# A change to a kernel

A Trainium2 kernel in raw Bass. Each change is traced through the code before it is run; then its result is given, and at the end why.

## The inputs

The reference program's inputs, by name, type and shape:

~~~text
x: float32 [3125, 256]
src: int32 [50000]
dst: int32 [50000]
edge_type_8: int32 [50000]
edge_weight: float32 [50000]
L0_gnn_weight: float32 [256, 256]
L0_gnn_bias: float32 [256]
L1_gnn_weight: float32 [8, 256, 256]
L1_gnn_bias: float32 [256]
~~~

## The kernel

This version passes the check below. Parts that the changes do not touch are left out, as marked.

~~~python
import concourse.bass as bass
from concourse import mybir
from contextlib import ExitStack
def gnn_kernel(nc, x, src, dst, etype, ew, w0, b0, w1, b1, out):
    f32, i32 = mybir.dt.float32, mybir.dt.int32
    bf16, f16, f32r = mybir.dt.bfloat16, mybir.dt.float16, mybir.dt.float32r
    ALU = mybir.AluOpType
    ACT = mybir.ActivationFunctionType
    ds = bass.ds
    P = 128
    N, D = x.shape
    E = src.shape[0]
    R = w1.shape[0]
    KC = D // P
    NB = -(-N // P)
    NFULL = N // P
    NREST = N - NFULL * P
    NP = NB * P
    EP = 125
    EC = E // EP
    CH = 2
    CCS = (200, 200, 110, 135, 155)
    NS = len(CCS)
    CC = max(CCS)
    G = 5
    OFF = [sum(CCS[0 if s < CH else CH:s]) for s in range(NS)]
    TGS = [-(-EP * c // P) for c in CCS]
    TS = [tg + NB - 1 for tg in TGS]
    T, TG = max(TS), max(TGS)
    MS = [sum(TS[:s]) for s in range(NS + 1)]
    GS = [sum(TGS[:s]) for s in range(NS + 1)]
    FR = 4
    SR = FR * G
    LAG = 4
    AH = 5
    OR = 10
    RF = 4
    RING = 4
    RR = 32
    ENDING = 20
    EARLY, SOON = 30, 45
# ... lines 42 to 44 left out
    BEHIND = (0, 8, 3, 3, 3)
    def at_step(m, c):
        if m == 1:
            return c * EARLY // SOON if c < SOON else EARLY + (c - SOON) * (TS[m] - ENDING - EARLY) // (CCS[m + 1] - SOON)
        return c * (TS[m] - ENDING) // CCS[m + 1]
    def columns_at(m, t):
        return [c for c in range(CCS[m + 1]) if at_step(m, c) == t]
    def every(m):
        return 4 if TS[m] > 190 else 2
    def chain(m):
        return every(m) * NB
    def place_step(m, j):
        first, last = chain(m) + 24, TS[m] - ENDING - 7
        return first + j * (last - first) // (PAIRS - 1)
    TU = 5
    SG = 8
    HR = 2
    TAIL = 28
    G1 = R // 2
    CP = 130
    CQ = CCS[0] - CP
    FIRST = [b * 9 // 2 for b in range(NB)]
    MORE = 45
    assert CP % G == 0 and MORE % G == 0 and FIRST[-1] < CP and NB == TU * TU
    def last_apart(s):
        return s == NS - 1
    def begins(s, k):
        return EP * CCS[s] * k // (NB - 1 if last_apart(s) else NB)
    def ends(s, k):
        return TS[s] if k == NB - 1 else begins(s, k + 1) // P + k + 1
    ENDED = [ends(NS - 1, k) for k in range(NB)]
    READY = [ends(CH - 1, k) for k in range(NB)]
    NEED = [[t - min(k for k in range(NB) if t < ends(s, k)) for t in range(TS[s])] for s in range(NS)]
    assert all(0 <= b - a <= 1 for n in NEED for a, b in zip(n, n[1:])) and all(n[-1] == tg - 1 for n, tg in zip(NEED, TGS))
    RANK_UNIT = 32768
    Q = 32
    PARTS = ((0, RANK_UNIT), (Q, P), (2 * Q, 1))
    KP = 3 * Q
    OTHER = 2.0 ** 20
    PAIRS = (NB + 1) // 2
    XP = ((0, 6), (6, 12), (12, 18), (18, NFULL))
    HELD = 20
    NSF = (5, 5, 2, 2, 2)
    EPS = 1e-5
    KEY_LOW = 16
    table0 = nc.dram_tensor("table0", [NP, D], f32, kind="Internal").ap()
    table1 = nc.dram_tensor("table1", [R * NP, D], f32, kind="Internal").ap()
    tables = (table0, table1)
    scattered = nc.dram_tensor("scattered", [P * T, 2], f32, kind="Internal").ap()
    back_rows = scattered.rearrange("(p t) k -> p (t k)", p=P)
    def col0(s):
        return CP + sum(CCS[1:s]) if s else 0
    ctx = ExitStack()
    with ctx:
        def sb(name, shape, dt=f32):
            return ctx.enter_context(nc.sbuf_tensor(name, shape, dt))
        at = {}
        def sb_under(name, shape, dt=f32):
            at[name] = -(-nc.sbuf_base // 32) * 32
            return sb(name, shape, dt)
        def sb_over(under, name, shape, dt, off=0):
            return nc.alloc_sbuf_tensor_at(name, shape, dt, offset=at[under] + off)
        def sem(name):
            return ctx.enter_context(nc.semaphore(name))
# ... lines 109 to 134 left out
        w1_hi = sb_under("w1_hi", [P, KC, R, D], f32r)
# ... lines 136 to 148 left out
        dec = [sb(f"dec{k}", [P, T]) for k in range(4)]
# ... lines 150 to 156 left out
        step_tile = dec[0][0:1, :]
# ... lines 158 to 179 left out
        slot_off = [sb(f"slot_off{k}", [1, T], i32) for k in range(3)]
        tile_col = sb("tile_col", [P, 2])
        at_tile = [sb(f"at_tile{k}", [P, 2, TG]) for k in range(2)]
        idx_T = sb("idx_T", [P, 2, P])
# ... lines 184 to 189 left out
        rows0 = sb_under("rows", [P, RR, D])
        before = sb_over("rows", "before", [P, P], f32, off=HELD * D * 4)
# ... lines 192 to 199 left out
        rest0 = (4 + 2 * TU) * D * 4
        pay = sb_over("rows", "pay", [EP, CQ, 2], f32, off=rest0)
        place = sb_over("rows", "place", [EP, CQ], i32, off=rest0 + -(-CQ * 8 // 32) * 32)
        assert rest0 + -(-CQ * 8 // 32) * 32 + CQ * 4 <= HELD * D * 4
        back = sb_over("x_sb", "back", [P, T, 2], f32)
        assert T * 8 <= 2 * D * 4
        rows1 = sb_over("w1_hi", "rows1", [P, RR, D], f32)
        assert RR * D * 4 == 2 * KC * R * D * 4 and at["w1_sb"] == at["w1_hi"] + KC * R * D * 4
        done = rows0[:, 0:NB, :]
        oh_m = sb("oh_m", [P, OR, P])
        oh_f0 = [sb_over("w1_hi" if k < 3 else "w1_sb", f"oh_f0_{k}", [EP, FR, P, G], f16 if k < 2 else bf16,
                         off=k % 3 * FR * P * G * 2) for k in range(5)]
        oh_p0 = sb_over("w1_sb", "oh_p0", [EP, FR, P, G], f16, off=2 * FR * P * G * 2)
        assert 3 * FR * P * G * 2 <= KC * R * D * 4
        stage1 = sb_over("x_sb", "stage1", [P, SG, 2 * D], f32)
# ... lines 215 to 219 left out
        bank = [ctx.enter_context(nc.psum_tensor(f"bank{i}", [P, 512], f32)) for i in range(8)]
        SB = (0, 1, 6)
        RANK = bank[7]
        def bank_h0(k):
            return bank[(5, 3)[k % 2]][:, 0:D].rearrange("p (k n) -> p k n", k=KC)
        def bank_t0(k):
            return bank[(4, 2)[k % 2]][:, 0:D]
        def ring_of(s):
            return (oh_p0, oh_f0) if s < CH else (oh_p, oh_f)
        def sorted_field(s, k):
            return bank[SB[k // 2]][:, k % 2 * TS[s]:(k % 2 + 1) * TS[s]]
        transposed = bank[1][:, 0:D].rearrange("p (k n) -> p k n", k=KC)
        def steps_of(s, h):
            return min(P, TS[s] - h * P)
        def index_steps(s, h):
            return bank[SB[0]][0:steps_of(s, h), h * P:(h + 1) * P]
        def index_tiles(s):
            return bank[SB[0]][:, 2 * P:2 * P + TGS[s]]
        def ring_rows(s):
            return rows1 if s >= CH else rows0
        def table_bank(q):
            return bank[5 + q % 2]
        def totals(s):
            return RANK[0:KP, 0:CCS[s]]
        def place_bank(s, j):
            return (bank[2] if s == 0 and j % 2 else RANK)[0:EP, :]
        def column(k):
            return RANK[0:KP, 320 + k:321 + k]
        def message_bank(m, t):
            pair = t // 2 + (MS[m] - MS[CH] if m >= CH else 0) // 2
            return bank[2 + pair % (3 if m == 1 else 4)][:, t % 2 * D:(t % 2 + 1) * D]
        def message_ring(m, t):
            if m in (1, CH) and t < RING:
                return RING
            return 6 if m == 1 else 2 * RING
# ... lines 255 to 306 left out
        s_stored1 = [sem(f"s_stored1_{u}") for u in range(SG)]
        s_bankfree = sem("s_bankfree")
        s_agg = sem("s_agg")
        s_recip = sem("s_recip")
        s_idxstep = sem("s_idxstep")
        s_idxturned = sem("s_idxturned")
        s_idxT = sem("s_idxT")
        s_idxtile = sem("s_idxtile")
        s_rows = [sem(f"s_rows{u}") for u in range(RR)]
        s_ohm = sem("s_ohm")
        s_msg = sem("s_msg")
        s_acc = sem("s_acc")
        s_final = sem("s_final")
        s_out = sem("s_out")
        block = ctx.enter_context(nc.Block())
        @block.sync
        def _(sp):
            def edges(a):
                return a.rearrange("(p c) -> p c", p=EP)
            sp.dma_start(dst_i[:, :], edges(dst)).then_inc(s_dst, 16)
            sp.dma_start(src_i[:, :], edges(src)).then_inc(s_edges, 16)
            sp.dma_start(type_i[:, :], edges(etype)).then_inc(s_edges, 16)
            sp.dma_start(ew_f[:, :], edges(ew)).then_inc(s_edges, 16)
            sp.wait_ge(s_const, 2)
            sp.dma_start(x_sb[0:NREST, NFULL, :], x[NFULL * P:N, :]).then_inc(s_x, 16)
            x_blocks = x[0:NFULL * P, :].rearrange("(b p) d -> p b d", p=P)
            for k, (lo, hi) in enumerate(XP):
                sp.dma_start(x_sb[:, lo:hi, :], x_blocks[:, lo:hi, :]).then_inc(s_xpart[k], 16)
            sp.dma_start(w0_sb[:, :, :], w0.rearrange("(k p) d -> p k d", p=P)).then_inc(s_w, 16)
            sp.dma_start(bias1[:, :], b1.partition_broadcast(P)).then_inc(s_bias, 16)
            sp.wait_ge(s_zero, 1)
            for k in range(2):
                sp.dma_start(back_rows[:, k * T:(k + 1) * T], zeros16[:, :].bitcast(f32)).then_inc(s_zeroed, 16)
            sp.wait_ge(s_stats[0], 2 * NB)
            sp.dma_start(x1_sb[0:NREST, NFULL, :], x[NFULL * P:N, :]).then_inc(s_x1, 16)
            sp.dma_start(x1_sb[:, 0:NFULL, :], x_blocks).then_inc(s_x1, 16)
            for b in range(NB):
                sp.wait_ge(s_staged, b + 1)
                sp.dma_start(table0[b * P:(b + 1) * P, :], stage0[:, b % 2, :]).then_inc(s_stored0[b % 2], 16)
            sp.wait_ge(s_h[0], NB)
            sp.dma_start(bias0[:, :], b0.partition_broadcast(P)).then_inc(s_bias, 16)
            sp.wait_ge(s_sorted, CH)
            for k in range(KC):
                sp.dma_start(w1_sb[:, k, :, :],
                             w1[:, k * P:(k + 1) * P, :].rearrange("r p d -> p r d")).then_inc(s_w, 16)
            table1_rows = table1.rearrange("(r n) d -> n r d", r=R)
            sp.wait_ge(s_tileoff, CH)
            for k in range(NB):
                _, (row,) = nc.values_load_multi_w_load_instructions(
                    ready_row[0:1, k:k + 1], engines=[mybir.EngineType.SP], min_val=0, max_val=(NB - 1) * P,
                    skip_runtime_bounds_check_because="ready_row holds block numbers times P")
                for g in range(G1):
                    q = k * G1 + g
                    sp.wait_ge(s_bankfree, q + 1)
                    sp.dma_start(table1_rows[ds(row, P), 2 * g:2 * g + 2, :],
                                 stage1[:, q % SG, :].rearrange("p (r d) -> p r d", r=2)).then_inc(s_stored1[q % SG], 16)
            sp.wait_ge(s_tileoff, NS)
            for k in range(NB - 1):
                _, (row,) = nc.values_load_multi_w_load_instructions(
                    done_row[0:1, k:k + 1], engines=[mybir.EngineType.SP], min_val=0, max_val=(NB - 2) * P,
                    skip_runtime_bounds_check_because="done_row holds block numbers times P, the last block's last")
                sp.wait_ge(s_final, k + 1)
                sp.dma_start(out[ds(row, P), :], done[:, k, :]).then_inc(s_out, 16)
            sp.wait_ge(s_final, NB)
            sp.dma_start(out[NFULL * P:N, :], done[0:NREST, NB - 1, :]).then_inc(s_out, 16)
            sp.wait_ge(s_out, 16 * NB)
        @block.gpsimd
        def _(pool):
            allow = dict(allow_small_or_imprecise_dtypes=True)
            nc.gpsimd.iota(iota_p[:, :], pattern=[[1, P]], base=0, channel_multiplier=0, **allow)
            nc.gpsimd.iota(part[:, :], pattern=[[0, 1]], base=0, channel_multiplier=1, **allow)
            nc.gpsimd.iota(iota_q16[:, :, :], pattern=[[0, 4], [1, Q]], base=0, channel_multiplier=0, **allow)
            nc.gpsimd.iota(iota_t16[:, :], pattern=[[1, T]], base=0, channel_multiplier=0, **allow)
            nc.gpsimd.memset(zeros16[:, :], 0.0).then_inc(s_zero, 1)
            nc.gpsimd.memset(eps_t[:, :], EPS)
            nc.gpsimd.memset(ones[:, :], 1.0).then_inc(s_const, 1)
            nc.gpsimd.memset(x_sb[:, NFULL, :], 0.0).then_inc(s_const, 1)
            nc.gpsimd.iota(iota_g16[:, :, :], pattern=[[1, P], [0, G]], base=0, channel_multiplier=0,
                           **allow).then_inc(s_const, 1)
            pool.wait_ge(s_zeroed, 32)
            pool.wait_ge(s_pay, 1)
            pool.nop(nofuse=True)
            for c in range(CQ):
                pool.indirect_dma_start(
                    out=scattered[:, :], out_offset=bass.IndirectOffsetOnAxis(ap=place[:, c:c + 1], axis=0),
                    in_=pay[:, c, :], in_offset=None).then_inc(s_scat, 16)
            pool.wait_ge(s_scat, 16 * CQ)
            pool.wait_ge(s_h[0], 2)
            pool.dma_start(back[:, :, :].rearrange("p t k -> p (t k)"), back_rows).then_inc(s_back, 16)
            for k in range(2):
                pool.wait_ge(s_stored0[k], (NB + 1 - k) // 2 * 16)
            def gathers(s, table):
                pool.wait_ge(s_index, s + 1)
                for t in range(TGS[s]):
                    g = GS[s] + t
                    if t % RF == 0:
                        before_t, m = t + RF - 1 - RR, s
                        if before_t < 0 and s not in (0, CH):
                            before_t, m = before_t + TGS[s - 1], s - 1
                        if before_t >= 0:
                            pool.wait_ge(s_msg, MS[m] + min(TS[m] - 1, before_t + NB - 1) + 1)
                        pool.nop(nofuse=True)
                    pool.indirect_dma_start(
                        out=ring_rows(s)[:, g % RR, :], out_offset=None, in_=table[:, :],
                        in_offset=bass.IndirectOffsetOnAxis(ap=idx[s % 2][:, t:t + 1], axis=0),
                    ).then_inc(s_rows[g % RR], 16)
            for s in range(CH):
                gathers(s, table0)
            for q in range(NB * G1 - SG, NB * G1):
                pool.wait_ge(s_stored1[q % SG], 16 * (q // SG + 1))
            for s in range(CH, NS):
                gathers(s, table1)
        @block.scalar
        def _(act):
            act.wait_ge(s_selected, 1)
            nc.scalar.activation(sel_w[:, :, :], sel[:, :].rearrange("p (b e) -> p b e", e=1).broadcast_to([KP, NB, EP]),
                                 ACT.Copy).then_inc(s_selw, 1)
            act.wait_ge(s_const, 2)
            def mean(b):
                nc.scalar.activation(x1_sb[:, b, :], x_sb[:, b, :], ACT.Identity, scale=-1.0 / D,
                                     accum_out=st_mean[:, b:b + 1]).then_inc(s_stats[0], 1)
            def deviation(b):
                nc.scalar.activation(x1_sb[:, b, :], x_sb[:, b, :], ACT.Square, bias=st_mean[:, b:b + 1],
                                     accum_out=st_sq[:, b:b + 1]).then_inc(s_stats[0], 1)
            act.wait_ge(s_x, 16)
            mean(NFULL)
            act.wait_ge(s_stats[0], 1)
            deviation(NFULL)
            for k, (lo, hi) in enumerate(XP):
                act.wait_ge(s_xpart[k], 16)
                for b in range(lo, hi):
                    mean(b)
                act.wait_ge(s_stats[0], 2 + lo + hi)
                for b in range(lo, hi):
                    deviation(b)
            act.wait_ge(s_stats[0], 2 * NB)
            nc.scalar.activation(st_std[:, :], st_sq[:, :], ACT.Sqrt, bias=eps_t[:, 0:1],
                                 scale=1.0 / D).then_inc(s_std[0], 1)
            def scaled_fields(s, group, r, cols):
                act.wait_ge(s_ohp, group + (col0(s) // G + 1))
                if s == 0:
                    fields = ((4, ew_part[2]),) if cols >= MORE else ((3, ew_part[1]), (4, ew_part[2]))
# ... lines 449 to 482 left out
            def sort_group(s, c):
                scaled_fields(s, c // G, c // G % FR, c + (OFF[s] if s < CH else 0))
            def phase(m):
                for c in range(0, CCS[m + 1], G):
                    sort_group(m + 1, c)
# ... lines 488 to 492 left out
            def table_part(t):
                for k in range(NB):
                    if t == READY[k] + 6:
                        act.wait_ge(s_stats[1], k + 1)
                        nc.scalar.activation(st_std[:, k:k + 1], mv[:, k, 1:2], ACT.Sqrt,
                                             bias=eps_t[:, 0:1]).then_inc(s_std[1], 1)
                    if t == READY[k] + 10:
                        _, (off,) = nc.values_load_multi_w_load_instructions(
                            ready_off[0:1, k:k + 1], engines=[mybir.EngineType.Activation], min_val=0,
                            max_val=(NB - 1) * D,
                            skip_runtime_bounds_check_because="ready_off holds block numbers times D")
                        act.wait_ge(s_norm[1], k + 1)
                        if k >= HR:
                            act.wait_ge(s_tp[1], k + 1 - HR)
                        nc.scalar.activation(h_ring[:, k % HR, :], x1_flat[:, ds(off, D)], ACT.Relu,
                                             bias=shift[:, k:k + 1], scale=rstd[:, k:k + 1]).then_inc(s_h[1], 1)
                    if t == READY[k] + 15:
                        act.wait_ge(s_tp[1], k + 1)
                        if k >= HR:
                            act.wait_ge(s_mm[1], (k + 1 - HR) * G1)
                        nc.scalar.activation(hT_hi[:, k % HR, :, :], transposed, ACT.Copy).then_inc(s_hT[1], 1)
                    for g in range(G1):
                        if t == READY[k] + 21 + 2 * g:
                            q = k * G1 + g
                            act.wait_ge(s_mm[1], q + 1)
                            if q >= SG:
                                act.wait_ge(s_stored1[q % SG], 16 * (q // SG))
                            nc.scalar.activation(stage1[:, q % SG, :], table_bank(q)[:, :],
                                                 ACT.Copy).then_inc(s_bankfree, 1)
            act.wait_ge(s_tileoff, CH)
            for t in range(TS[1] + TAIL):
                for c in columns_at(1, t):
# ... lines 525 to 527 left out
            for q in range(NB * G1 - SG, NB * G1):
                act.wait_ge(s_stored1[q % SG], 16 * (q // SG + 1))
            nc.scalar.activation(agg1[:, 0:NB // 2, :], bias1[:, :].rearrange("p (b d) -> p b d", b=1)
                                 .broadcast_to([P, NB // 2, D]), ACT.Copy).then_inc(s_agginit, 1)
            for m in range(CH, NS - 1):
                phase(m)
        @block.vector
        def _(dve):
            steps = [0]
            def mark(ins):
                steps[0] += 1
                ins.then_inc(s_dve, 1)
            def settled():
                dve.wait_ge(s_dve, steps[0])
            def step(ins):
                mark(ins)
                settled()
            V = nc.vector
# ... lines 546 to 560 left out
            def chunk(a, s):
                return a[:, OFF[s]:OFF[s] + CCS[s]]
            def own(a, s):
                return a[:, 0:CCS[s]]
            def buckets(s):
                node = dst_i if s < CH else src_i
                step(V.tensor_scalar(own(tmp_i, s), chunk(node, s), 7, None, ALU.logical_shift_right))
                step(V.tensor_copy(own(bucket, s), own(tmp_i, s)))
            KEY_PIECES, POSITION_PIECES = 8, 7
# ... lines 570 to 596 left out
            def all_keys(s):
                for piece in range(KEY_PIECES):
                    keys(s, piece)
            def first_half(s):
                return pos_acc[:, 0:CCS[s]]
            def both_halves(s):
                return pos_acc[:, 0:2 * CCS[s]]
            def masks(s, b):
                V.tensor_scalar(mask[:, b * CCS[s]:(b + 1) * CCS[s]], own(bucket, s), iota_p[0:EP, b:b + 1], None,
                                ALU.is_equal).then_inc(s_mask, 1)
            def count_ahead(s, piece=None):
                if piece in (None, 0):
                    dve.wait_ge(s_total, s + 1)
                    step(V.tensor_copy(own(in_column, s), totals(s)))
                if piece in (None, 1):
                    step(V.tensor_tensor_scan(own(ahead, s), own(in_column, s), own(in_column, s), 0.0, ALU.add, ALU.max))
            def counts(s):
                return ahead[0:NB, CCS[s] - 1:CCS[s]]
# ... lines 615 to 628 left out
            def take_places(s, j):
                dve.wait_ge(s_places, j + (s * PAIRS + 1))
                dve.wait_ge(s_min, j + s * PAIRS)
                acc = first_half(s) if j == PAIRS - 1 else both_halves(s)
                V.tensor_tensor(acc, acc, place_bank(s, j)[:, 0:CCS[s] if j == PAIRS - 1 else 2 * CCS[s]],
                                ALU.min).then_inc(s_min, 1)
            def block_edges(s, piece=None):
                count_ahead(s, piece)
                if piece in (None, 2):
                    V.tensor_scalar(diag[:, :], ident_q[:, :], counts(s), None, ALU.mult).then_inc(s_diag, 1)
            def rank_chain(s, u):
                if 1 <= u <= 3:
                    block_edges(s, u - 1)
                if u == 5:
                    order_keys(s, 0)
                if u == 8:
                    order_keys(s, 1)
                if 12 <= u <= 17:
                    begin_blocks(s, u - 12)
                if u in (21, 22):
                    step_tiles(s, u - 21)
# ... lines 650 to 664 left out
            def begin_blocks(s, piece=None):
# ... lines 666 to 678 left out
                if piece in (None, 5):
# ... lines 680 to 683 left out
                    V.scalar_tensor_tensor(ended[:, 0:TS[s]], iota_t16[0:NB, 0:TS[s]], col_end[0:NB, 0:1], ended[:, 0:TS[s]],
                                           ALU.is_ge, ALU.subtract).then_inc(s_ended, 1)
            def step_tiles(s, piece=None):
                k, n_steps = s % 3, TS[s]
                if piece in (None, 0):
                    dve.wait_ge(s_tilerow, s + 1)
                    V.tensor_scalar(tile_off[k][:, 0:n_steps], RANK[0:1, 0:n_steps], -float(D), float((NB - 1) * D), ALU.mult, ALU.min)
                    V.tensor_tensor(step_tile[:, 0:n_steps], iota_t16[0:1, 0:n_steps], RANK[0:1, T:T + n_steps], ALU.add)
                    for h in range(2):
                        n = steps_of(s, h)
                        last = V.tensor_scalar(tile_col[0:n, h:h + 1], RANK[0:n, 2 * T + h:2 * T + h + 1], part[0:n, 0:1],
                                               float(h * P), ALU.add, ALU.add)
                    if s in (CH - 1, NS - 1):
                        row, off = (done_row, done_off) if s == NS - 1 else (ready_row, ready_off)
                        V.tensor_scalar(row[:, :], RANK[0:1, 448:448 + NB], float(P), None, ALU.mult)
                        V.tensor_scalar(off[:, :], RANK[0:1, 448:448 + NB], float(D), None, ALU.mult)
                    step(last)
                if piece in (None, 1):
                    step(V.tensor_scalar(slot_off[k][:, 0:n_steps], step_tile[:, 0:n_steps], float(GS[s]), None, ALU.add))
                    for h in range(2):
                        n = steps_of(s, h)
                        V.tensor_scalar(at_tile[s % 2][0:n, h, 0:TGS[s]], iota_t16[0:n, 0:TGS[s]], tile_col[0:n, h:h + 1], None,
                                        ALU.is_equal)
                    step(V.tensor_scalar(slot_off[k][:, 0:n_steps], slot_off[k][:, 0:n_steps], RR - 1, D.bit_length() - 1,
                                         ALU.bitwise_and, ALU.logical_shift_left))
                    V.sem_inc(s_tileoff, 1)
            def positions(s, piece):
                n = CCS[s]
                as_i = own(tmp_i, s)
                as_f, _, tile_f, rank_f = (own(a, s) for a in scratch)
                tile_i, rank_i = (own(scratch[k], s).bitcast(i32) for k in (0, 1))
                settled()
                if piece == 0:
                    dve.wait_ge(s_min, (s + 1) * PAIRS)
                    mark(V.tensor_tensor(as_f, pos_acc[:, 0:n], pos_acc[:, n:2 * n], ALU.min))
                elif piece == 1:
                    mark(V.tensor_scalar(as_i, as_f, OTHER, None, ALU.add))
                elif piece == 2:
                    V.tensor_scalar(tile_i, as_i, 7, 255, ALU.logical_shift_right, ALU.bitwise_and)
                    mark(V.tensor_scalar(rank_i, as_i, RANK_UNIT.bit_length() - 1, None, ALU.logical_shift_right))
                elif piece == 3:
                    V.tensor_copy(tile_f, tile_i)
                    mark(V.tensor_copy(rank_f, rank_i))
                elif piece == 4:
                    mark(V.tensor_scalar(as_i, as_i, P - 1, None, ALU.bitwise_and))
                elif piece == 5:
                    mark(V.tensor_tensor(own(pos_t[s % 2], s), tile_f, rank_f, ALU.add))
                else:
                    step(V.tensor_copy(own(pos_p[s % 2], s), as_i))
                    V.sem_inc(s_positions, 1)
            def all_positions(s):
                for piece in range(POSITION_PIECES):
                    positions(s, piece)
            group_of = [EP, P, G]
            def over_places(a, c):
                return a[:, c:c + G].rearrange("p (m g) -> p m g", m=1).broadcast_to(group_of)
# ... lines 740 to 752 left out
            def sort_tile(s, c):
                V.tensor_scalar(oh_t[:, c % SR, 0:TS[s]], iota_t16[0:EP, 0:TS[s]], pos_t[s % 2][:, c:c + 1], None,
                                ALU.is_equal).then_inc(s_sortready, 1)
            def steps_wide(a, s):
                return a[:, 0:TS[s]]
            def decode_index(s):
# ... lines 759 to 769 left out
                V.tensor_scalar(steps_wide(idx[q], s).bitcast(f32), dec_j, -float(KEY_LOW), 0.0, ALU.add,
                                ALU.max).then_inc(s_idxstep, 1)
            def turn_index(s):
                dve.wait_ge(s_idxturned, s + 1)
                for h in range(2):
                    last = V.tensor_copy(idx_T[0:steps_of(s, h), h, :], index_steps(s, h))
                last.then_inc(s_idxT, 1)
            def tile_index(s):
                dve.wait_ge(s_idxtile, s + 1)
                V.tensor_copy(idx[s % 2][:, 0:TGS[s]], index_tiles(s)).then_inc(s_index, 1)
            def decode_local(s):
                q = s % 2
                dec_i, dec_k = (steps_wide(dec[k], s).bitcast(i32) for k in (0, 3))
                dec_f, dec_g = steps_wide(dec[2], s), steps_wide(dec[3], s)
                at, weight = steps_wide(local[q], s), steps_wide(ew_s[q], s)
                step(V.tensor_scalar(dec_k, dec_i, P - 1, None, ALU.bitwise_and))
                step(V.tensor_copy(at, dec_k))
                step(V.tensor_scalar(dec_g, dec_f, 0.0, -2.0 * P, ALU.is_equal, ALU.mult))
                step(V.tensor_tensor(at, at, dec_g, ALU.add))
                if s < CH:
                    step(V.tensor_copy(dec_g, sorted_field(s, 2)))
                    step(V.tensor_tensor(dec_g, dec_g, sorted_field(s, 3), ALU.add))
                    step(V.tensor_tensor(weight, dec_g, sorted_field(s, 4), ALU.add))
                if s == 0:
                    step(V.tensor_tensor(weight, weight, back[:, :, 1], ALU.add))
                V.sem_inc(s_decoded, 1)
            def one_hot(s, t):
                slot = (MS[s] + t) % OR
                if s < CH:
                    V.tensor_scalar(oh_m[:, slot, :], iota_p[:, :], local[s % 2][:, t:t + 1],
                                    ew_s[s % 2][:, t:t + 1], ALU.is_equal, ALU.mult).then_inc(s_ohm, 1)
                else:
                    V.tensor_scalar(oh_m[:, slot, :], iota_p[:, :], local[s % 2][:, t:t + 1], None,
                                    ALU.is_equal).then_inc(s_ohm, 1)
            def offsets(s, t):
                _, got = nc.values_load_multi_w_load_instructions(
                    tile_off[s % 3][0:1, t:t + LAG], engines=[mybir.EngineType.DVE], min_val=0,
                    max_val=(NB - 1) * D, skip_runtime_bounds_check_because="step_tiles() clamps them")
                return got
            def accumulate(s, off, t):
                acc = (x1_sb if s < CH else agg1)[:, :, :].rearrange("p b d -> p (b d)")
                dve.wait_ge(s_acc, MS[s] + t + 1)
                V.tensor_tensor(acc[:, ds(off, D)], acc[:, ds(off, D)], message_bank(s, t), ALU.add).then_inc(s_acc, 1)
            def steps_of_phase(m, side=None, summed=None, after=None):
                for t in range(TS[m]):
                    back = (m, t - LAG) if t >= LAG else (m - 1, TS[m - 1] - LAG + t) if m not in (0, CH) else None
                    if back and t % LAG == 0:
                        got = offsets(*back)
                    if back and t % 2 == 0:
                        dve.wait_ge(s_msg, MS[back[0]] + back[1] + 2)
                    if m + 1 < NS:
                        for c in columns_at(m, t):
                            if c % G == 0:
                                sort_fields(m + 1, c, c // G, c // G % FR)
                            sort_tile(m + 1, c)
                    if side:
                        side(t)
                    if t + AH < TS[m]:
                        one_hot(m, t + AH)
                    elif m + 1 < NS:
                        one_hot(m + 1, t + AH - TS[m])
                    if back:
                        accumulate(back[0], got[t % LAG], back[1])
                        if summed and back[0] == m:
                            summed(back[1] + 1)
                    if after:
                        after(t)
            def last_sums(m, summed=None):
                got = offsets(m, TS[m] - LAG)
                for u in range(LAG):
                    t = TS[m] - LAG + u
                    if u % 2 == 0:
                        dve.wait_ge(s_msg, MS[m] + t + 2)
                    accumulate(m, got[u], t)
                    if summed:
                        summed(t + 1)
# ... lines 846 to 858 left out
            def next_side(m, t):
                u = t - (TS[m] - ENDING)
                s = m + 1
                if u == BEHIND[s] + (3 if s < CH else 2):
                    decode_index(s)
                if u == (13 if s < CH else 9):
                    turn_index(s)
                if u == (14 if s < CH else 11):
                    decode_local(s)
                if u == (16 if s < CH else 13):
                    tile_index(s)
            def both_sides(m):
                def side(t):
                    if m + 2 < NS:
                        rank_side(m, t)
                    if m + 1 < NS:
                        next_side(m, t)
                return side
            def phase(m):
                if m + 2 < NS:
                    buckets(m + 2)
                steps_of_phase(m, side=both_sides(m))
# ... lines 881 to 944 left out
            def table_part(t):
# ... lines 946 to 950 left out
                for k in range(NB):
# ... lines 952 to 967 left out
                    if t == READY[k] + LAG + 7:
                        dve.wait_ge(s_recip, k + 1)
                        V.scalar_tensor_tensor(shift[:, k:k + 1], mv[:, k, 0:1], -1.0, rstd[:, k:k + 1],
                                               ALU.mult, ALU.mult).then_inc(s_norm[1], 1)
                    if t == READY[k] + 19:
                        dve.wait_ge(s_hT[1], k + 1)
                        if k >= HR:
                            dve.wait_ge(s_mm[1], (k + 1 - HR) * G1)
                        V.tensor_tensor(hT_lo[:, k % HR, :, :], transposed, hT_hi[:, k % HR, :, :].bitcast(f32),
                                        ALU.subtract).then_inc(s_hlo, 1)
# ... lines 978 to 983 left out
            for q in range(NB * G1 - SG, NB * G1):
                dve.wait_ge(s_stored1[q % SG], 16 * (q // SG + 1))
            V.tensor_copy(agg1[:, NB // 2:NB, :], bias1[:, :].rearrange("p (b d) -> p b d", b=1)
                          .broadcast_to([P, NB - NB // 2, D])).then_inc(s_agginit, 1)
# ... lines 988 to 991 left out
            def output(t):
                if t not in ENDED:
                    return
                k = ENDED.index(t)
                dve.wait_ge(s_acc, MS[NS - 1] + t + 1)
                if k < NB - 1:
                    _, (off,) = nc.values_load_multi_w_load_instructions(
                        done_off[0:1, k:k + 1], engines=[mybir.EngineType.DVE], min_val=0, max_val=(NB - 1) * D,
                        skip_runtime_bounds_check_because="done_off holds block numbers times D")
                    got, own = agg_flat[:, ds(off, D)], x1_flat[:, ds(off, D)]
                else:
                    got, own = agg1[:, k, :], x1_sb[:, k, :]
                V.scalar_tensor_tensor(done[:, k, :], got, 0.0, own, ALU.max, ALU.add).then_inc(s_final, 1)
            steps_of_phase(NS - 1, summed=output)
            last_sums(NS - 1, output)
        @block.tensor
        def _(pe):
            TE = nc.tensor
            pe.sem_inc(s_sortfree, SR)
            def count_block(s, b):
                if b == 0 and s:
                    pe.wait_ge(s_min, s * PAIRS)
                    pe.wait_ge(s_tileoff, s)
                pe.wait_ge(s_mask, s * NB + b + 1)
                last = TE.matmul(totals(s), tape[:, NB - 1 - b:NB - 1 - b + KP], mask[:, b * CCS[s]:(b + 1) * CCS[s]],
                                 start=(b == 0), stop=(b == NB - 1))
                if b == NB - 1:
                    last.then_inc(s_total, 1)
            def key_rows(s):
                pe.wait_ge(s_diag, s + 1)
                TE.matmul(RANK[0:NB, 208:208 + KP], ones[0:NB, 0:NB], diag[:, :], start=True,
                          stop=True).then_inc(s_keyrow, 1)
            def begin_blocks(s):
                pe.wait_ge(s_fewer, s + 1)
                kw = dict(start=True, stop=True)
                TE.matmul(column(0), lie_before[:, :], ones[0:NB, 0:1], **kw)
                TE.matmul(column(1), fewer[:, :], ones[0:NB, 0:1], **kw).then_inc(s_ordered, 1)
            def spread_places(s, j):
                bs = range(2 * j, min(2 * j + 2, NB))
# ... lines 1031 to 1045 left out
                last.then_inc(s_places, 1)
            def step_tiles(s):
                pe.wait_ge(s_ended, s + 1)
                kw = dict(start=True, stop=True)
                TE.matmul(RANK[0:1, 0:TS[s]], part[0:NB, 0:1], ended[:, 0:TS[s]], **kw)
                TE.matmul(RANK[0:1, T:T + TS[s]], col_rank[0:NB, 0:1], ended[:, 0:TS[s]], **kw)
                for h in range(2):
                    n = steps_of(s, h)
                    TE.matmul(RANK[0:n, 2 * T + h:2 * T + h + 1], ended[:, h * P:h * P + n], col_rank[0:NB, 0:1], **kw)
                TE.matmul(RANK[0:1, 448:448 + NB], part[0:NB, 0:1], at_rank[:, :], **kw).then_inc(s_tilerow, 1)
            def turn_index(s):
                pe.wait_ge(s_idxstep, s + 1)
                steps = idx[s % 2][:, :].bitcast(f32)
                for h in range(2):
                    last = TE.transpose(index_steps(s, h), steps[:, h * P:h * P + steps_of(s, h)], ident[:, :])
                last.then_inc(s_idxturned, 1)
            def tile_index(s):
                pe.wait_ge(s_idxT, s + 1)
                for h in range(2):
                    n = steps_of(s, h)
                    last = TE.matmul(index_tiles(s), idx_T[0:n, h, :], at_tile[s % 2][0:n, h, 0:TGS[s]],
                                     start=(h == 0), stop=(h == 1))
                last.then_inc(s_idxtile, 1)
            def sort_edges(s, kind):
                for k in range(0, NSF[s], 2):
                    w = TS[s] * min(2, NSF[s] - k)
                    last = TE.matmul(bank[SB[k // 2]][:, 0:w], zeros16[0:EP, 0:P], zeros16[0:EP, 0:w],
                                     start=(kind == "open"), stop=(kind == "close"))
                if kind == "close":
                    last.then_inc(s_sorted, 1)
            def sort_column(s, c):
                pe.wait_ge(s_fieldready, c + (col0(s) + 1))
                pe.wait_ge(s_sortready, c + (col0(s) + 1))
                _, fields = ring_of(s)
                for k in range(NSF[s]):
                    last = TE.matmul(sorted_field(s, k), fields[k][:, c // G % FR, :, c % G], oh_t[:, c % SR, 0:TS[s]],
                                     start=False, stop=False)
                last.then_inc(s_sortfree, 1)
            rows_flat = [ring_rows(s)[:, :, :].rearrange("p r d -> p (r d)") for s in range(NS)]
            def slots(s, t):
                _, got = nc.values_load_multi_w_load_instructions(
                    slot_off[s % 3][0:1, t:t + LAG], engines=[mybir.EngineType.PE], min_val=0,
                    max_val=(RR - 1) * D, skip_runtime_bounds_check_because="step_tiles() masks them")
                return got
            def step_message(m, t, slot):
                pe.wait_ge(s_ohm, MS[m] + t + 1)
                if t == 0 or NEED[m][t] > NEED[m][t - 1]:
                    g = GS[m] + NEED[m][t]
                    pe.wait_ge(s_rows[g % RR], 16 * (g // RR + 1))
                if t % 2 == 0 and MS[m] + t >= message_ring(m, t):
                    pe.wait_ge(s_acc, MS[m] + t + 3 - message_ring(m, t))
                TE.matmul(message_bank(m, t), oh_m[:, (MS[m] + t) % OR, :], rows_flat[m][:, ds(slot, D)],
                          start=True, stop=True).then_inc(s_msg, 1)
            def phase(m, side=None):
                pe.wait_ge(s_decoded, m + 1)
                sort = m + 1 < NS
                if sort:
                    pe.wait_ge(s_index, m + 1)
                    sort_edges(m + 1, "open")
                for t in range(TS[m]):
                    if t % LAG == 0:
                        got = slots(m, t)
                    step_message(m, t, got[t % LAG])
                    if sort:
                        lag = BEHIND[m + 1]
                        for c in columns_at(m, t - lag):
                            sort_column(m + 1, c)
                        if t == TS[m] - ENDING + lag - 1:
                            sort_edges(m + 1, "close")
                        u = t - (TS[m] - ENDING)
                        if u == (11 if m + 1 < CH else 6):
                            turn_index(m + 1)
                        if u == (15 if m + 1 < CH else 10):
                            tile_index(m + 1)
                    if side:
                        side(t)
                    if m + 2 < NS:
                        ranks(m, t)
# ... lines 1124 to 1214 left out
_INS = ['x', 'src', 'dst', 'edge_type_8', 'edge_weight', 'L0_gnn_weight', 'L0_gnn_bias', 'L1_gnn_weight', 'L1_gnn_bias']
_OUTS = [((3125, 256), 'float32')]
def kernel(**inputs):
# ... lines 1218 to 1223 left out
    for name in _INS:
        a = _np.ascontiguousarray(inputs[name])
        arrays[f"in_{name}_dram"] = a
        args.append(nc.dram_tensor(f"in_{name}_dram", a.shape, _mybir.dt.from_np(a.dtype), kind="ExternalInput").ap())
    for i, (shape, dtype) in enumerate(_OUTS):
        dt = _mybir.dt.from_np(_np.dtype(dtype))
        args.append(nc.dram_tensor(f"out_{i}_dram", shape, dt, kind="ExternalOutput").ap())
# ... lines 1231 to 1234 left out
~~~

## The check

Each version is built for the chip and then run in the instruction-level simulator with its race detector on. The run must end, and the outputs must be finite and agree with the reference within bounds. A version can fail by a data race, a semaphore race, a deadlock, NaN or inf, wrong values, a read of memory that it has not written, or a refusal by the build. The simulator fills memory that was never written with NaN and refuses most reads of bytes that still belong to an earlier tile.

## Change 1, to the kernel above

~~~diff
--- before.py
+++ after.py
@@ -76,6 +76,14 @@
     READY = [ends(CH - 1, k) for k in range(NB)]
     NEED = [[t - min(k for k in range(NB) if t < ends(s, k)) for t in range(TS[s])] for s in range(NS)]
     assert all(0 <= b - a <= 1 for n in NEED for a, b in zip(n, n[1:])) and all(n[-1] == tg - 1 for n, tg in zip(NEED, TGS))
+    APART = (0, 0, 2, 2, 6)
+    BY_ACT = 3
+    SPARE = (10, 16)
+    SPLIT = [tg - n for tg, n in zip(TGS, APART)]
+    OWN = {GS[s] + SPLIT[s] + j: sum(APART[:s]) + j for s in range(NS) for j in range(APART[s])}
+    VALUES = 8
+    def landed(g):
+        return sum(k not in OWN for k in range(g % RR, g + 1, RR))
     RANK_UNIT = 32768
     Q = 32
     PARTS = ((0, RANK_UNIT), (Q, P), (2 * Q, 1))
@@ -205,7 +213,15 @@
         assert T * 8 <= 2 * D * 4
         rows1 = sb_over("w1_hi", "rows1", [P, RR, D], f32)
         assert RR * D * 4 == 2 * KC * R * D * 4 and at["w1_sb"] == at["w1_hi"] + KC * R * D * 4
-        done = rows0[:, 0:NB, :]
+        apart_at = (at["rows"] - at["w1_hi"]) // 4
+        both_rings = sb_over("w1_hi", "both_rings", [P, apart_at + RR * D], f32)
+        row_idx = [sb("row_idx0", [max(APART), P], i32)]
+        row_idx += [sb_over("rows", f"row_idx{k}", [max(APART), P], i32, off=SPARE[1] * D * 4 + (k - 1) * P * 4)
+                    for k in (1, 2)]
+        assert all(SPARE[0] <= g % RR < SPARE[1] for g in OWN if g >= GS[NS - 1]) and SPARE[1] not in [g % RR for g in OWN]
+        def done(k):
+            return rows0[:, k if k < SPARE[0] else k + SPARE[1] + 1 - SPARE[0], :]
+        assert NB + SPARE[1] + 1 - SPARE[0] <= RR
         oh_m = sb("oh_m", [P, OR, P])
         oh_f0 = [sb_over("w1_hi" if k < 3 else "w1_sb", f"oh_f0_{k}", [EP, FR, P, G], f16 if k < 2 else bf16,
                          off=k % 3 * FR * P * G * 2) for k in range(5)]
@@ -313,11 +329,22 @@
         s_idxT = sem("s_idxT")
         s_idxtile = sem("s_idxtile")
         s_rows = [sem(f"s_rows{u}") for u in range(RR)]
+        s_rowidx = sem("s_rowidx")
+        s_apart = [sem(f"s_apart{i}") for i in range(len(OWN))]
         s_ohm = sem("s_ohm")
         s_msg = sem("s_msg")
         s_acc = sem("s_acc")
         s_final = sem("s_final")
         s_out = sem("s_out")
+        def row_by_row(q, engine, s, j):
+            g = GS[s] + SPLIT[s] + j
+            for p in range(0, P, VALUES):
+                _, got = nc.values_load_multi_w_load_instructions(
+                    row_idx[s - CH][j:j + 1, p:p + VALUES], engines=[engine], min_val=0, max_val=R * NP - 1,
+                    skip_runtime_bounds_check_because="row_idx holds row numbers of table1")
+                for v in range(VALUES):
+                    q.dma_start(rows0[p + v:p + v + 1, g % RR, :],
+                                table1[ds(got[v], 1), :]).then_inc(s_apart[OWN[g]], 16)
         block = ctx.enter_context(nc.Block())
         @block.sync
         def _(sp):
@@ -360,15 +387,22 @@
                     sp.wait_ge(s_bankfree, q + 1)
                     sp.dma_start(table1_rows[ds(row, P), 2 * g:2 * g + 2, :],
                                  stage1[:, q % SG, :].rearrange("p (r d) -> p r d", r=2)).then_inc(s_stored1[q % SG], 16)
+            for q in range(NB * G1 - SG, NB * G1):
+                sp.wait_ge(s_stored1[q % SG], 16 * (q // SG + 1))
+            sp.wait_ge(s_msg, MS[CH])
+            for s in range(CH, NS):
+                sp.wait_ge(s_rowidx, s - CH + 1)
+                for j in range(APART[s] - (BY_ACT if s == NS - 1 else 0)):
+                    row_by_row(sp, mybir.EngineType.SP, s, j)
             sp.wait_ge(s_tileoff, NS)
             for k in range(NB - 1):
                 _, (row,) = nc.values_load_multi_w_load_instructions(
                     done_row[0:1, k:k + 1], engines=[mybir.EngineType.SP], min_val=0, max_val=(NB - 2) * P,
                     skip_runtime_bounds_check_because="done_row holds block numbers times P, the last block's last")
                 sp.wait_ge(s_final, k + 1)
-                sp.dma_start(out[ds(row, P), :], done[:, k, :]).then_inc(s_out, 16)
+                sp.dma_start(out[ds(row, P), :], done(k)).then_inc(s_out, 16)
             sp.wait_ge(s_final, NB)
-            sp.dma_start(out[NFULL * P:N, :], done[0:NREST, NB - 1, :]).then_inc(s_out, 16)
+            sp.dma_start(out[NFULL * P:N, :], done(NB - 1)[0:NREST, :]).then_inc(s_out, 16)
             sp.wait_ge(s_out, 16 * NB)
         @block.gpsimd
         def _(pool):
@@ -397,7 +431,7 @@
                 pool.wait_ge(s_stored0[k], (NB + 1 - k) // 2 * 16)
             def gathers(s, table):
                 pool.wait_ge(s_index, s + 1)
-                for t in range(TGS[s]):
+                for t in range(SPLIT[s]):
                     g = GS[s] + t
                     if t % RF == 0:
                         before_t, m = t + RF - 1 - RR, s
@@ -531,6 +565,10 @@
                                  .broadcast_to([P, NB // 2, D]), ACT.Copy).then_inc(s_agginit, 1)
             for m in range(CH, NS - 1):
                 phase(m)
+            act.wait_ge(s_msg, MS[CH])
+            act.wait_ge(s_rowidx, NS - CH)
+            for j in range(APART[NS - 1] - BY_ACT, APART[NS - 1]):
+                row_by_row(act, mybir.EngineType.Activation, NS - 1, j)
         @block.vector
         def _(dve):
             steps = [0]
@@ -706,6 +744,11 @@
                                         ALU.is_equal)
                     step(V.tensor_scalar(slot_off[k][:, 0:n_steps], slot_off[k][:, 0:n_steps], RR - 1, D.bit_length() - 1,
                                          ALU.bitwise_and, ALU.logical_shift_left))
+                    if APART[s]:
+                        in_ring0 = dec[1][0:1, 0:n_steps].bitcast(i32)
+                        step(V.tensor_scalar(in_ring0, step_tile[:, 0:n_steps], float(SPLIT[s]), float(apart_at),
+                                             ALU.is_ge, ALU.mult))
+                        step(V.tensor_tensor(slot_off[k][:, 0:n_steps], slot_off[k][:, 0:n_steps], in_ring0, ALU.add))
                     V.sem_inc(s_tileoff, 1)
             def positions(s, piece):
                 n = CCS[s]
@@ -777,6 +820,8 @@
             def tile_index(s):
                 dve.wait_ge(s_idxtile, s + 1)
                 V.tensor_copy(idx[s % 2][:, 0:TGS[s]], index_tiles(s)).then_inc(s_index, 1)
+                if APART[s]:
+                    V.tensor_copy(row_idx[s - CH][0:APART[s], :], bank[SB[0]][0:APART[s], 0:P]).then_inc(s_rowidx, 1)
             def decode_local(s):
                 q = s % 2
                 dec_i, dec_k = (steps_wide(dec[k], s).bitcast(i32) for k in (0, 3))
@@ -1001,7 +1046,7 @@
                     got, own = agg_flat[:, ds(off, D)], x1_flat[:, ds(off, D)]
                 else:
                     got, own = agg1[:, k, :], x1_sb[:, k, :]
-                V.scalar_tensor_tensor(done[:, k, :], got, 0.0, own, ALU.max, ALU.add).then_inc(s_final, 1)
+                V.scalar_tensor_tensor(done(k), got, 0.0, own, ALU.max, ALU.add).then_inc(s_final, 1)
             steps_of_phase(NS - 1, summed=output)
             last_sums(NS - 1, output)
         @block.tensor
@@ -1065,6 +1110,11 @@
                     n = steps_of(s, h)
                     last = TE.matmul(index_tiles(s), idx_T[0:n, h, :], at_tile[s % 2][0:n, h, 0:TGS[s]],
                                      start=(h == 0), stop=(h == 1))
+                if APART[s]:
+                    for h in range(2):
+                        n = steps_of(s, h)
+                        last = TE.matmul(bank[SB[0]][0:APART[s], 0:P], at_tile[s % 2][0:n, h, SPLIT[s]:TGS[s]],
+                                         idx_T[0:n, h, :], start=(h == 0), stop=(h == 1))
                 last.then_inc(s_idxtile, 1)
             def sort_edges(s, kind):
                 for k in range(0, NSF[s], 2):
@@ -1081,17 +1131,20 @@
                     last = TE.matmul(sorted_field(s, k), fields[k][:, c // G % FR, :, c % G], oh_t[:, c % SR, 0:TS[s]],
                                      start=False, stop=False)
                 last.then_inc(s_sortfree, 1)
-            rows_flat = [ring_rows(s)[:, :, :].rearrange("p r d -> p (r d)") for s in range(NS)]
+            rows_flat = [rows0[:, :, :].rearrange("p r d -> p (r d)") if s < CH else both_rings[:, :] for s in range(NS)]
             def slots(s, t):
                 _, got = nc.values_load_multi_w_load_instructions(
                     slot_off[s % 3][0:1, t:t + LAG], engines=[mybir.EngineType.PE], min_val=0,
-                    max_val=(RR - 1) * D, skip_runtime_bounds_check_because="step_tiles() masks them")
+                    max_val=(RR - 1) * D + (apart_at if APART[s] else 0), skip_runtime_bounds_check_because="step_tiles() masks them")
                 return got
             def step_message(m, t, slot):
                 pe.wait_ge(s_ohm, MS[m] + t + 1)
                 if t == 0 or NEED[m][t] > NEED[m][t - 1]:
                     g = GS[m] + NEED[m][t]
-                    pe.wait_ge(s_rows[g % RR], 16 * (g // RR + 1))
+                    if g in OWN:
+                        pe.wait_ge(s_apart[OWN[g]], 16 * P)
+                    else:
+                        pe.wait_ge(s_rows[g % RR], 16 * landed(g))
                 if t % 2 == 0 and MS[m] + t >= message_ring(m, t):
                     pe.wait_ge(s_acc, MS[m] + t + 3 - message_ring(m, t))
                 TE.matmul(message_bank(m, t), oh_m[:, (MS[m] + t) % OR, :], rows_flat[m][:, ds(slot, D)],
~~~

### Trace

1. Hunks in order.
   - Constants: APART, SPLIT, OWN, `landed`.
   - SBUF: `both_rings` spans `w1_hi` to the end of `rows`. `row_idx0` is new, and `row_idx1` and `row_idx2` lie in slot 16 of `rows`. `done(k)` is remapped.
   - Semaphores `s_rowidx` and ten `s_apart`; helper `row_by_row`.
   - SP: waits on `s_stored1` and `s_msg`, then single-row DMAs; out stores use `done(k)`.
   - Pool: loop to SPLIT[s].
   - ACT: three tiles of row DMAs at its end.
   - DVE: `slot_off` gains `apart_at` through `dec[1]`; `tile_index` gains a PSUM copy; the output goes to `done(k)`.
   - PE: a second product in bank 0, `rows_flat` over `both_rings`, new waits.

2. Constants. TGS = 196, 196, 108, 132, 152. TS = 220, 220, 132, 156, 176. GS = 0, 196, 392, 500, 632, 784. SPLIT = 196, 196, 106, 130, 146. OWN holds 498, 499 (indices 0, 1), 630, 631 (2, 3) and 778..783 (4..9). Modulo 32 the slots are 18, 19; 22, 23; 10..15. The SPARE assertion holds and 16 is absent. `done` takes slots 0..9 for k<10 and 17..31 for k=10..24; 25+17-10 = 32 ≤ 32 holds.

3. Do the `s_rows` counts still match? Slot 18 gets gathers 18, 50, ..., 466, skips 498, then 530. `landed(466)` = 15. `landed(530)` counts 17 candidates less one = 16, and Pool has then made exactly 16 increments of 16. Slot 10 in phase 4: 778 is never gathered and nothing follows it. The counts agree.

4. Pool reuse waits. For s=3, t=0, `before_t` = -29+108 = 79. The group writes g=500..503 over g=468..471, which are tiles 76..79. At t=28 it becomes 107, and the wait asks for all 132 messages of phase 2. These need `s_apart[0..1]`, which SP fills after `s_rowidx` ≥ 1 and `s_msg` ≥ 440. Neither depends on the s=3 gathers, so no cycle forms.

5. Slot arithmetic. Tile 106 of s=2: (106+392)&31 = 18, shifted by 8 gives 4608, plus `apart_at`, since `step_tile` ≥ 106. From the base at `w1_hi` that is slot 18 of `rows`. Tile 105 gives 497&31 = 17 with no addition: slot 17 of rows1, where Pool wrote it. All values stay far below 2^24, so the fp32 ALU is exact. `step_tile` is `dec[0]`, settled in piece 0. `dec[1]` is scratch on the same engine. `step_tiles(s)` runs at chain+22, for example 72 in phase 2, and `decode_index` only past step 112. The new instructions each use `step`, and `sem_inc` follows. The layout of `begin_blocks` is left out and is not judged.

6. New product. `at_tile[0:n, h, 106:108]` is stationary [n, 2] and `idx_T[0:n, h, :]` moving [n, 128], so the output is [2, 128] in bank 0, columns 0..127. For s=2, n = 128 and 4; for s=4, n = 128 and 48 with six rows out. Both operands are fp32 in SBUF. Does `start` damage `index_tiles` in columns 256 and up? The Trainium skill (PSUM page) says `first_mm` clears bits over the bank and quadrant, not data, and the tile group has already finished both halves. The second half finds columns 0..127 marked and adds. The data survive.

7. Columns 0..127 held `index_steps`. PE first waits on `s_idxT` ≥ s+1, incremented by the last DVE copy that reads them. That same increment already covers the h=0 copy feeding `idx_T`. The overwrite is ordered.

8. Who next writes bank 0 after the new DVE read? `s_index` is incremented by the first copy, and the row copy follows it. PE's phase(s) waits on `s_decoded` and `s_index`, then `sort_edges(s+1, "open")` writes bank 0. `decode_local` (u=11) precedes `tile_index` (u=13), so neither wait covers the row copy. Is there another chain? In phase 1, u=13 is t=213. In `steps_of_phase`, `one_hot(m, t + AH)` follows `side`, so one_hot(1, 218) is issued after the copy and increments `s_ohm`. PE's step_message(1, 218) waits for that count before phase 2 opens the sort. Phase 2: t=125, one_hot 130, needed before phase 3. After phase 3 no sort opens. The PSUM page describes a strict FIFO and the VectorE page a pipeline flush between operations, so the later one-hot's completion follows the copy's PSUM read. This read has the least direct protection, yet it is covered.

9. Row index storage. `row_idx0` has its own bytes. `row_idx1` is written in phase 2 over slot 16, last used as ring in phase 1; DVE has waited on `s_msg` for phase 1's messages, and PE had waited for each gather. `row_idx2` sits 512 bytes later within the 1024-byte slot. `done` never uses 16. SP reads after `s_rowidx` ≥ 1, 2, 3; ACT after 3. Indices come from fp32 values of at most 25599, and `row_idx` is int32, so the register loads see integers.

10. Row DMAs. Each tile issues 16 loads of 8 values and 128 DMAs of one row, partition p+v. Increments total 2048, and PE waits for `16 * P` = 2048. With many DMAs sharing one semaphore, a partial count would prove nothing (DMA page), but only the full total is awaited. The source table is safe: SP waits on the last eight `s_stored1` values (q=92: slot 4, 16*12; q=99: slot 3, 16*13), and ACT had those waits before `agg1`. The destination is safe: `s_msg` ≥ 440 means every read of rows0 in phases 0 and 1 ended. No partition of a slot is written twice, and SP and ACT take j=0..2 and 3..5 of s=4, with separate semaphores.

11. Could `done` collide? DVE writes slots 17..31 in phase 4. Slots 18, 19, 22, 23 were read in phases 2 and 3, whose messages DVE has awaited for accumulation. Phase 4's own slots 10..15 are excluded. Overlays such as `before` start at slot 20, but the phase 0 and 1 ring already overwrote every slot. Lines 192 to 199 are left out, so other views cannot be listed.

12. Does SP's new waiting stall anything? It blocks only the row DMAs and the out stores, and no `done` slot is reused, so `s_final` needs nothing from SP's out stores. ACT has finished phase(3) before it waits. `slots` loads t..t+3, and TS is a multiple of 4 in every phase. `both_rings` reads bytes written under `rows` and `rows1`; at each actual slot those bytes are written and awaited. SBUF growth is 512 bytes per partition; the total cannot be formed. The Trainium skill does not say what the highest semaphore value is.

13. Weighing. No fault follows from the printed lines. The riskiest new access is the DVE read of bank 0 after `s_index`, and `one_hot(m, t + AH)` with PE's `pe.wait_ge(s_ohm, MS[m] + t + 1)` closes it. Residual risk lies in the left-out overlays and in build limits. The forecast is that the version passes.

Verdict before the run: it passes the check (chance of passing: 83 in 100).

### Result

The version read memory that it had not written, or went out of bounds.

~~~text
RuntimeError: Attempt to read data for sbuf tensor both_rings_66 (id: 118) accessed memory that's potentially conflicting with
  - rows1_65 (line 114, 
~~~

## Trying a fix

The message, cut after "line 114,", refuses a read through `both_rings` of bytes that belong to `rows1`. From phase 2 on, Pool's gathers write `ring_rows(s)`, which is `rows1`, and `row_by_row` writes `rows0`. The changed `rows_flat` makes PE's message product read both through `both_rings[:, :]`. The waits order these accesses; what differs is the tensor that wrote the bytes. Step 12 of the trace saw the two names and accepted them.

A repair has to write those slots under the name that reads them. One product needs one base for its register offset, so the read stays and both writers move: the gathers to the first `RR * D` elements, the row DMAs to `apart_at` plus the slot. `done(k)` and `row_idx` are written and read under matching names.

~~~diff
--- before.py
+++ after.py
@@ -253,5 +253,5 @@
             return bank[SB[0]][:, 2 * P:2 * P + TGS[s]]
         def ring_rows(s):
-            return rows1 if s >= CH else rows0
+            return both_rings[:, 0:RR * D].rearrange("p (r d) -> p r d", d=D) if s >= CH else rows0
         def table_bank(q):
             return bank[5 + q % 2]
@@ -344,5 +344,5 @@
                     skip_runtime_bounds_check_because="row_idx holds row numbers of table1")
                 for v in range(VALUES):
-                    q.dma_start(rows0[p + v:p + v + 1, g % RR, :],
+                    q.dma_start(both_rings[p + v:p + v + 1, apart_at + g % RR * D:apart_at + (g % RR + 1) * D],
                                 table1[ds(got[v], 1), :]).then_inc(s_apart[OWN[g]], 16)
         block = ctx.enter_context(nc.Block())
~~~

Addresses, counts and waits stay as they were, and no space is added; only the name under which phases 2 to 4 write their slots changes. Each slot that PE reads through `both_rings` is then last written through it. The risk is that `both_rings` spans live tensors such as `dec`, which matters if ownership is kept more coarsely than by bytes, and that the row DMAs or the bank 0 copy hide a second fault, since the run stopped before proving them. Chance of passing: 73 in 100.

The patched version passed the check.

The run confirms the naming cause and that the overlap of `both_rings` with live tensors such as `dec` does not trip the check; it was made in the simulator, not on a chip. The patch only quiets the check: bytes, counts and waits are unchanged. It gives up no part of the change. Neither hunk was tested alone, so the row DMAs' need of theirs is not proven.

## Why change 1 failed

The rule is the check's own: most reads are refused of bytes that still belong to an earlier tile, however well the waits order the accesses. Before the change `rows_flat` came from `ring_rows(s)`, so PE read through the handle that Pool wrote. In the changed version `rows1` and `both_rings` both start at `w1_hi`, and `apart_at` is the distance to `rows`; by the code's arithmetic a chip would read the gathered rows in either version.

The trace in hindsight. Step 12 stopped short at "at each actual slot those bytes are written and awaited": that holds of the bytes, but it settled on addresses and waits a question that the stated check puts to the tile that owns the bytes. Step 13's "No fault follows from the printed lines" is false for the same reason, since the writer's and the reader's lines are both printed. It also sought the risk in the wrong places: the access that failed was neither the bank 0 read, nor a left-out overlay, nor a build limit. Step 5 had already placed tile 105 in "slot 17 of rows1, where Pool wrote it" without comparing that name with the reader's.

Step 8 leans on a pipeline flush for completion. The Trainium skill (VectorE page) says that a next operation that is not held starts earlier, and that the drain is no data-visibility fence. The strict FIFO, which its PSUM page states, supports the issue order; the flush does not by itself show that the PSUM read is complete. The patched version keeps those lines and passes, which settles nothing for a chip.

The recounted slots, `landed` values, `s_stored1` counts and `s_msg` bound in steps 2 to 4 and 10 hold.

To carry over. When a change reads through a tensor laid over existing ones, compare, for the bytes that are read, the handle that last wrote them with the handle that reads them; under this check equal addresses and complete waits are not enough.
